# A change to a kernel

A Trainium2 kernel in raw Bass. Each change is traced through the code before it is run; then its result is given, and at the end why.

## The inputs

From the reference program:

~~~python
kernel_name = 'mk_prb_d1_jaxref_r8_f1d0d9'
~~~

The reference program's inputs, by name, type and shape:

~~~text
L0_attn_hidden_states: float32 [8, 256, 256]
L0_attn_w_qkvz: float32 [256, 12288]
L0_attn_w_ba: float32 [256, 64]
L0_attn_conv_w: float32 [8192, 1, 4]
L0_attn_dt_bias: float32 [32]
L0_attn_A_log: float32 [32]
L0_attn_norm_w: float32 [128]
L0_attn_w_out: float32 [4096, 256]
L0_ffn_W_up: float32 [1024, 256]
L0_ffn_b_up: float32 [1024]
L0_ffn_W_down: float32 [128, 1024]
L0_ffn_b_down: float32 [128]
L0_ffn_W_q: float32 [1024, 128]
L0_ffn_keys: float32 [8, 45, 2, 64]
L0_ffn_down_embed: float32 [2048, 128]
L0_ffn_up_embed: float32 [2048, 256]
~~~

## The kernel

This version passes the check below. Parts that the changes do not touch are left out, as marked.

~~~python
from contextlib import ExitStack
import numpy as np
import concourse.bass as bass
from concourse import mybir
F32 = mybir.dt.float32
U32 = mybir.dt.uint32
ALU = mybir.AluOpType
ACT = mybir.ActivationFunctionType
AX_X = mybir.AxisListType.X
P = 128
D = 256
KD = D // P
TILES = 16
HEADS = 16
R = 2
VH = HEADS * R
TASKS = 8
PASSES = 64
U = 8
# ... lines 20 to 26 stand in the diff
BL = 16
NB = P // BL
# ... lines 29 to 35 stand in the diff
    def level(n):
        off = (p // (2 * n) == j // (2 * n)) & (p // n == j // n + 1)
        return np.eye(P) - off
    eye = np.broadcast_to(np.eye(BL).reshape(1, BL * BL), (P, BL * BL))
# ... lines 40 to 44 left out
def program(nc, x, wkq, wvz, ckq, cvv, woh, wba, dtb, alog, nw, wup, bup, wdn, bdn, wq, keys, table, consts, out):
    ctx = ExitStack()
    with ctx:
        def sb(name, shape, dt=F32):
            return ctx.enter_context(nc.sbuf_tensor(name, shape, dt))
        def sem(name):
            return ctx.enter_context(nc.semaphore(name))
        ps = ctx.enter_context(nc.psum_tensor("ps", [P, 8, 512], F32))
        cst = sb("cst", [P, NC * P + 16])
        acc = sb("acc", [P, TILES, D])
        xnT = sb("xnT", [P, KD, TILES * P])
        idx_all = sb("idx_all", [P, TILES, EH * K], U32)
        prob_all = sb("prob_all", [P, TILES, EH * K])
        h2_all = sb("h2_all", [P, TILES, P])
        gates = sb("gates", [P, 4, TILES, VH])
        ones = sb("ones", [P, 16])
        powers = sb("powers", [P, 16])
        nwc = sb("nwc", [P, 1])
        def mask(c, n=1):
            m = cst[:, c * P:(c + 1) * P]
            return m if n == 1 else m.unsqueeze(1).broadcast_to([P, n, P])
# ... lines 66 to 71 stand in the diff
        arrived = sem("arrived")
        go = sem("go")
        passed = sem("passed")
        s_ones = sem("s_ones")
        zeroed = sem("zeroed")
        resumed = sem("resumed")
        gathered = sem("gathered")
        WT = P * P + P
        whole = nc.dram_tensor("whole", (3, TASKS * WT), F32, kind="Internal").ap()
        def matrices(s, g=None):
            w = whole[s].rearrange("(t e) -> t e", e=WT)[:, 0:P * P].rearrange("t (p c) -> p t c", p=P)
            return w if g is None else w[:, 4 * g:4 * g + 4, :]
# ... lines 84 to 96 stand in the diff
        block = ctx.enter_context(nc.Block())
        class Step:
            def __init__(self, eng, s):
                self.eng, self.s, self.n = eng, s, 0
            def did(self, ins):
                ins.then_inc(self.s, 1)
                self.n += 1
                return self.n
            def wait(self, n=None):
                self.eng.wait_ge(self.s, self.n if n is None else n)
        per = dict(proj_t=6, diff_t=2, kk_t=2, ss_t=2, e_t=6, x_t=4, xt_t=6, v_t=3, y0_t=1, yt_t=2, s_t=1, o0_t=1, ks_t=2,
# ... lines 108 to 110 left out
                   gn_p=1, gm_p=2, rms_p=1, y_p=2, pick_p=1, norm_p=1, mt_p=2, w_vz=32, xb_in=16, wo_in=16, w_kq=32,
                   blocks_out=32, blocks_in=16, inv_out=32, inv_in=64)
        place = {"u": 0}
        def at(name, n):
            return place["u"] * per[name] + n
        def last(name, n=None):
            return (place["u"] - 1) * per[name] + (per[name] if n is None else n)
        def end_pass(eng, n):
            eng.drain().then_inc(arrived, 1)
            eng.wait_ge(go, n + 1)
            eng.sem_inc(resumed)
        route = ExitStack()
        def rb(name, shape, dt=F32):
            return route.enter_context(nc.sbuf_tensor(name, shape, dt))
        N = 4 * P
        wup_sb = rb("wup_sb", [P, KD, C])
        wdn_sb = rb("wdn_sb", [P, C // P, P])
        wq_sb = rb("wq_sb", [P, 8 * P])
        bup_sb = rb("bup_sb", [P, C // P])
        bdn_sb = rb("bdn_sb", [P, 1])
        wba_sb = rb("wba_sb", [P, KD, 2 * VH])
# ... lines 132 to 142 stand in the diff
        qTg = rb("qTg", [P, 8, N])
        sim = rb("sim", [P, 4, 16 * NK])
        top = rb("top", [P, 16, K])
        topi = rb("topi", [P, 16 * K], U32)
        topf = rb("topf", [P, 16, K])
        grid = rb("grid", [P, EH, K * K])
        sc = rb("sc", [P, 4, EH, K])
# ... lines 150 to 154 left out
        ex = rb("ex", [P, 4 * EH, K])
        den = rb("den", [P, 4 * EH])
        gt = [rb(f"gt{i}", [P, TILES, VH]) for i in range(6)]
        aexp = rb("aexp", [P, VH])
        route.close()
        Wkq = sb("Wkq", [P, KD, 2 * P])
        Wvz = sb("Wvz", [P, KD, 4 * P])
        cwkq = sb("cwkq", [P, 2, 4])
# ... lines 163 to 191 left out
        E = sb("E", [P, TASKS, P])
# ... lines 193 to 195 left out
        S = sb("S", [P, 2, R * P])
# ... lines 197 to 207 left out
        KCH, QCH = 0, 1
# ... lines 209 to 213 left out
        def _(sp):
            tiles = x.rearrange("(t p) d -> p t d", p=P)
            for ready, loads in (
# ... lines 217 to 224 stand in the diff
            sp.wait_ge(s_ones, 2)
            for half in range(2):
                for a in range(2):
                    sp.dma_start(keys_sb[64 * a:64 * a + 64, 4 * half:4 * half + 4, NK * a:NK * a + NK],
                                 keys[half, :, a::2, :]).then_inc(loaded, 16)
            def clear(n):
# ... lines 231 to 239 stand in the diff
                if place["u"]:
                    sp.wait_ge(sm["proj_t"], last("proj_t"))
                    sp.wait_ge(sm["conv_v"], last("conv_v"))
                    sp.wait_ge(sm["out_t"], last("out_t"))
                sp.dma_start(Wvz[:, :, :], wvz[bass.ds(f % HEADS, 1), :, :, :].rearrange("a p k c -> p (a k) c")).then_inc(sm["w_vz"], 16)
                sp.dma_start(cwv[:, :, :], cvv[bass.ds(f % HEADS, 1), :, :, :].rearrange("a p k c -> p (a k) c")).then_inc(sm["w_vz"], 16)
                sp.dma_start(xb[:, :, :], xnT[:, :, bass.ds((f // HEADS) * N, N)]).then_inc(sm["xb_in"], 16)
                if b is not None:
                    load_wo((b + HEADS - 1) % HEADS)
                for g in range(2):
                    sp.wait_ge(sm["at_v"], at("at_v", g + 1))
                    sp.dma_start(matrices(0, g), AT2[nx][:, 4 * g:4 * g + 4, :]).then_inc(sm["blocks_out"], 16)
# ... lines 252 to 258 stand in the diff
                sp.wait_ge(sm["inv_out"], at("inv_out", 32))
                if b is not None:
                    sp.wait_ge(sm["xt_t"], at("xt_t", 2))
                for g in range(2):
                    for s, dst in enumerate((X16, XT16)):
                        sp.dma_start(dst[:, 4 * g:4 * g + 4, :], matrices(1 + s, g)).then_inc(sm["inv_in"], 16)
                sp.wait_ge(sm["inv_in"], at("inv_in", 64))
                sp.wait_ge(sm["w_kq"], at("w_kq", 32))
                sp.wait_ge(sm["w_vz"], at("w_vz", 32))
# ... lines 268 to 284 stand in the diff
                    it = U * group + u
                    one_pass((it + 1) % PASSES, 1 - u % 2, it)
                clear(group + FIRST)
            place["u"] = 0
            load_wo(HEADS - 1)
            o = out.rearrange("(t p) d -> p t d", p=P)
            sp.dma_start(o[:, 0:TILES - 4, :], acc[:, 0:TILES - 4, :]).then_inc(s_out, 16)
            for b in range(2):
                t = TILES - 4 + 2 * b
                sp.wait_ge(sm["acc_v"], at("acc_v", b + 1))
                sp.dma_start(o[:, t:t + 2, :], acc[:, t:t + 2, :]).then_inc(s_out, 16)
            sp.wait_ge(sm["wo_in"], at("wo_in", 16))
            sp.wait_ge(s_out, 48)
# ... lines 298 to 355 stand in the diff
                    for a in range(4 * g, 4 * g + 4):
                        done = pe.transpose(ps[:, 2 + g, (a % 4) * P:(a % 4 + 1) * P], xg[:, a, :], ident)
                    done.then_inc(sm["yt_t"], 1)
            def finish_out(g):
                pe.wait_ge(sm["wo_in"], at("wo_in", 16))
                pe.wait_ge(sm["yT_s"], at("yT_s", g + 1))
                for c in range(2):
                    for r in range(R):
                        done = mm(ps[:, 2 + g, c * D:(c + 1) * D], yT[:, task(g, c, r), :], wo[:, r, :],
                                  start=r == 0, stop=r == R - 1)
                done.then_inc(sm["out_t"], 1)
            def one_pass(f, nx, back):
# ... lines 368 to 370 left out
                def projection(u):
                    bank = (7, 6, 7, 6, 7, 6)[u]
                    if u < 4:
                        w = Wkq[:, :, u * P:(u + 1) * P] if u < 2 else Wvz[:, :, (u - 2) * P:(u - 1) * P]
                        for k in range(KD):
                            done = mm(ps[:, bank, :], w[:, k, :], xnT[:, k, bass.ds(pn * N, N)], start=k == 0, stop=k == KD - 1)
                    else:
                        for t in range(2 * (u - 4), 2 * (u - 4) + 2):
                            for k in range(KD):
                                done = mm(ps[:, bank, (t % 2) * 256:(t % 2) * 256 + 256], xb[:, k, t * P:(t + 1) * P],
                                          Wvz[:, k, 2 * P:4 * P], start=k == 0, stop=k == KD - 1)
                    done.then_inc(sm["proj_t"], 1)
                def differences(g):
                    mm(ps[:, 7 - g, :], mask(C_GT), gm[:, 4 * g:4 * g + 4, :].rearrange("p a i -> p (a i)"),
                       start=True, stop=True).then_inc(sm["diff_t"], 1)
                def products(w, bank):
                    pe.wait_ge(sm["silu_s"], at("silu_s", w + 1))
                    for t in range(4):
                        done = mm(ps[:, bank, t * P:(t + 1) * P], qkv[:, KCH, t * P:(t + 1) * P],
                                  qkv[:, w, t * P:(t + 1) * P], start=True, stop=True)
                    done.then_inc(sm["kk_t"], 1)
                def squares(w, bank):
                    pe.wait_ge(sm["sq_s"], at("sq_s", w + 1))
                    for t in range(4):
                        done = mm(ps[:, bank, t:t + 1], sq[:, w, t * P:(t + 1) * P], ones[:, 0:1], start=True, stop=True)
                    done.then_inc(sm["ss_t"], 1)
                def level_E(lv):
                    src = X16 if lv == 0 else X
                    for g in range(2):
                        if lv:
                            pe.wait_ge(sm["x_s"], at("x_s", 2 * (lv - 1) + g + 1))
                        for a in range(4 * g, 4 * g + 4):
                            done = mm(ps[:, g, (a % 4) * P:(a % 4 + 1) * P], AT_b[:, a, :], src[:, a, :], start=True, stop=True)
                        done.then_inc(sm["e_t"], 1)
                def level_X(lv, g):
# ... lines 406 to 411 left out
                    if lv < len(LEVELS) - 1:
                        for a in range(4 * g, 4 * g + 4):
                            done = mm(ps[:, 2 + g, (a % 4) * P:(a % 4 + 1) * P], src[:, a, :], E[:, a, :], start=True, stop=True)
                        done.then_inc(sm["x_t"], 1)
# ... lines 416 to 419 left out
                    for a in range(4 * g, 4 * g + 4):
                        done = mm(ps[:, 4 + g, (a % 4) * P:(a % 4 + 1) * P], E[:, a, :], src[:, a, :], start=True, stop=True)
                    done.then_inc(sm["xt_t"], 1)
                def four(bank, c, lhs, rhs):
                    for b in range(2):
                        for r in range(R):
                            a, o = task(b, c, r), (2 * b + r) * P
# ... lines 427 to 432 stand in the diff
                    pe.wait_ge(sm["z_s"], last("z_s", 1))
                differences(0)
                if place["u"]:
                    pe.wait_ge(sm["z_s"], last("z_s"))
                differences(1)
# ... lines 438 to 442 left out
                if place["u"]:
                    pe.wait_ge(sm["w_kq"], last("w_kq"))
# ... lines 445 to 456 left out
                if back:
# ... lines 458 to 460 left out
                    for t in range(4):
                        for r in range(R):
                            o = ((t % 2) * R + r) * P
                            done = pe.transpose(ps[:, 2 + t // 2, o:o + P], qkv_b[:, 2 + r, t * P:(t + 1) * P], ident)
# ... lines 465 to 467 left out
                    for b in range(2):
                        done = pe.transpose(ps[:, 0, b * P:(b + 1) * P], qkv_b[:, KCH, 2 * b * P:(2 * b + 1) * P], ident)
# ... lines 470 to 487 left out
                if back:
                    pe.wait_ge(sm["ys0_v"], at("ys0_v", 2))
                    four(0, 0, lambda b, r, a: Kd[:, b, r, :], Y).then_inc(sm["s_t"], 1)
                    if place["u"]:
                        pe.wait_ge(sm["mt_p"], last("mt_p"))
# ... lines 493 to 497 left out
                if back:
                    pe.wait_ge(sm["S_s"], at("S_s", 1))
                    for w, bank in ((KCH, 1), (QCH, 5)):
                        for b in range(2):
                            t = 2 * b + 1
                            done = mm(ps[:, bank, b * 256:b * 256 + 256], qkv_b[:, w, t * P:(t + 1) * P], S[:, b, :], start=True, stop=True)
                        done.then_inc(sm["ks_t"], 1)
# ... lines 505 to 509 left out
                if back:
                    pe.wait_ge(sm["ys1_v"], at("ys1_v", 2))
# ... lines 512 to 518 stand in the diff
                    one_pass((U * group + u + 1) % PASSES, 1 - u % 2, True)
                end_pass(pe, group + FIRST)
            place["u"] = 0
            finish_transposes()
            finish_out(0)
            finish_out(1)
# ... lines 525 to 567 stand in the diff
                        a = task(b, c, r)
                        A(yT[:, a, :], xg[:, a, :], ACT.Square, accum_out=sumsq[:, a:a + 1]).then_inc(sm["sumsq_s"], 1)
            def finish():
                for g in range(2):
                    act.wait_ge(sm["yt_t"], at("yt_t", g + 1))
                    A(yT[:, 4 * g:4 * g + 4, :], ps[:, 2 + g, :].rearrange("p (a i) -> p a i", a=4), ACT.Copy, scale=nwc[:, 0:1]).then_inc(sm["yT_s"], 1)
            def one_pass(nx, back):
                qkv, z = qkv2[nx], z2[nx]
# ... lines 576 to 581 stand in the diff
                        act.wait_ge(sm["conv_v"], at("conv_v", u - 1))
                    elif place["u"]:
                        act.wait_ge(sm["conv_v"], last("conv_v", u + 3))
                    bank = (7, 6, 7, 6)[u]
                    w = cwkq[:, u, 3:4] if u < 2 else cwv[:, u - 2, 3:4]
                    A(raw[:, u % 2, :], ps[:, bank, :], ACT.Copy).then_inc(sm["tap_s"], 1)
                    A(qkv[:, u, :], ps[:, bank, :], ACT.Copy, scale=w).then_inc(sm["tap_s"], 1)
                def silu(u):
                    act.wait_ge(sm["conv_v"], at("conv_v", u + 1))
                    A(qkv[:, u, :], qkv[:, u, :], ACT.Silu).then_inc(sm["silu_s"], 1)
                    if u < 2:
                        act.wait_ge(sm["silu_s"], at("silu_s", u + 1))
                        A(sq[:, u, :], qkv[:, u, :], ACT.Square).then_inc(sm["sq_s"], 1)
                def silu_z(n):
                    act.wait_ge(sm["proj_t"], at("proj_t", 5 + n))
                    A(z[:, 2 * n:2 * n + 2, :], ps[:, 7 - n, :].rearrange("p (t c) -> p t c", t=2), ACT.Silu).then_inc(sm["z_s"], 1)
# ... lines 598 to 605 left out
                if place["u"]:
                    act.wait_ge(sm["mt_p"], last("mt_p"))
# ... lines 608 to 634 left out
                if back:
# ... lines 636 to 641 left out
                    for b in range(2):
                        for r in range(R):
                            a = task(b, 0, r)
                            A(Kd[:, b, r, :], ps[:, 0, b * P:(b + 1) * P], ACT.Copy, scale=cols_b[:, 2, a:a + 1]).then_inc(sm["rv_s"], 1)
# ... lines 646 to 651 left out
                if back:
                    act.wait_ge(sm["s_t"], at("s_t", 1))
                    A(S[:, :, :], ps[:, 0, :].rearrange("p (b d) -> p b d", b=2), ACT.Copy).then_inc(sm["S_s"], 1)
                silu(2)
                silu_z(0)
                if back:
                    act.wait_ge(sm["ks_t"], at("ks_t", 2))
                    for b in range(2):
                        for r in range(R):
                            a = task(b, 1, r)
                            A(QS[:, b, r * P:(r + 1) * P], ps[:, 5, (2 * b + r) * P:(2 * b + r + 1) * P], ACT.Copy,
                              scale=cols_b[:, 1, a:a + 1]).then_inc(sm["qs_s"], 1)
                    act.wait_ge(sm["out_t"], at("out_t", 2))
                    act.wait_ge(sm["xg_v"], at("xg_v", 4))
                    squares(0)
# ... lines 667 to 673 stand in the diff
                    one_pass(1 - u % 2, True)
                end_pass(act, group + FIRST)
# ... lines 676 to 678 left out
            finish()
        @block.gpsimd
# ... lines 681 to 697 stand in the diff
                pool.wait_ge(sm["rms_p"], at("rms_p", 1))
                for g in range(2):
                    pool.tensor_tensor(xg[:, 4 * g:4 * g + 4, :], xg[:, 4 * g:4 * g + 4, :],
                                       rms[:, 4 * g:4 * g + 4].unsqueeze(2).broadcast_to([P, 4, P]), ALU.mult).then_inc(sm["y_p"], 1)
            def gate_sums(f, calls=1):
                pool.tensor_copy(gn[:, :].rearrange("p (t r) -> p t r", t=4),
                                 gates[:, 3, bass.ds(4 * (f // HEADS), 4), bass.ds(R * (f % HEADS), R)]).then_inc(sm["gn_p"], 1)
                pool.wait_ge(sm["gn_p"], at("gn_p", calls))
                for g in range(2):
                    pool.tensor_tensor(gm[:, 4 * g:4 * g + 4, :], mask(C_LE, 4),
                                       gn[:, 4 * g:4 * g + 4].unsqueeze(2).broadcast_to([P, 4, P]), ALU.mult).then_inc(sm["gm_p"], 1)
            def picks(f):
                pool.tensor_copy(pick[:, :], idx_all[:, bass.ds(f // 4, 1), bass.ds((f % 4) * 16, 16)].rearrange("p a c -> p (a c)"))\
                    .then_inc(sm["pick_p"], 1)
            def gather(k0):
                pool.wait_ge(sm["pick_p"], at("pick_p", 1))
                for k in range(k0, k0 + K // 2):
                    for s in range(2):
                        m = K * s + k
                        pool.indirect_dma_start(rows[:, m, :], None, table[:, :],
                                                bass.IndirectOffsetOnAxis(ap=pick[:, m:m + 1], axis=0)).then_inc(gathered, 16)
            def one_pass(f, nx, n):
# ... lines 720 to 725 left out
                pool.tensor_copy(xr[:, :, :].rearrange("n j i -> n (j i)"), cst[0:NB * TASKS, C_EYE * P:(C_EYE + 2) * P]).then_inc(sm["zero_p"], 1)
# ... lines 727 to 733 left out
                if n is not None:
                    finish()
                    pool.wait_ge(sm["mix_v"], at("mix_v", 1))
                gather(K // 2)
                pool.wait_ge(sm["ssk_v"], at("ssk_v", 2))
                pool.tensor_tensor(norm2[nx][:, :], ss[:, :, :].rearrange("p w t -> p (w t)"), both, ALU.pow).then_inc(sm["norm_p"], 1)
                pool.wait_ge(sm["exp_done"], at("exp_done", 2))
                pool.wait_ge(sm["kq_v"], at("kq_v", 1))
                for g in range(2):
                    pool.tensor_tensor(MT2[nx][:, 4 * g:4 * g + 4, :].rearrange("p (t r) i -> p t r i", r=R),
                                       kq[:, 2 * g:2 * g + 2, :].unsqueeze(2).broadcast_to([P, 2, R, P]),
                                       DT[:, 4 * g:4 * g + 4, :].rearrange("p (t r) i -> p t r i", r=R), ALU.mult).then_inc(sm["mt_p"], 1)
# ... lines 746 to 750 left out
            pool.memset(QS[:, :, :], 0.0).then_inc(zeroed, 1)
            pool.memset(z2[1][:, :, :], 0.0).then_inc(zeroed, 1)
# ... lines 753 to 759 stand in the diff
                    it = U * group + u
                    one_pass((it + 1) % PASSES, 1 - u % 2, it)
                end_pass(pool, group + FIRST)
            place["u"] = 0
            finish()
            pool.wait_ge(gathered, 256 * (PASSES + 1))
        @block.vector
# ... lines 767 to 774 stand in the diff
                st.wait()
                for a in range(16):
                    ins = V.max_index(topi[:, K * a:K * a + K], top[:, a, :], sims[a])
                    if a == 15:
                        ins.then_inc(sm["sim_v"], 1)
                    else:
                        st.did(ins)
                st.did(V.tensor_tensor(grid[:, :, :].rearrange("p h (a b) -> p h a b", a=K),
# ... lines 783 to 789 stand in the diff
                st.wait()
                for h in range(EH):
                    st.did(V.max_index(pk[:, K * h:K * h + K], sc[:, t, h, :], grid[:, h, :]))
                st.wait()
                st.did(V.tensor_scalar(pki[:, 0, :], pk[:, :], 3, None, ALU.logical_shift_right))
                st.did(V.tensor_scalar(pki[:, 1, :], pk[:, :], 7, None, ALU.bitwise_and))
                st.wait()
                st.did(V.tensor_copy(pkf[:, :, :], pki[:, :, :]))
                st.wait()
                for s in range(2):
                    st.did(V.tensor_tensor(hot[:, s, :, :], iota8.unsqueeze(1).broadcast_to([P, EH * K, K]),
                                           pkf[:, s, :].unsqueeze(2).broadcast_to([P, EH * K, K]), ALU.is_equal))
                st.wait()
                for s in range(2):
                    v = hot[:, s, :, :].rearrange("p (h k) m -> p h k m", h=EH)
                    st.did(V.tensor_tensor(v, v, topf[:, EH * s:EH * s + EH, :].unsqueeze(2).broadcast_to([P, EH, K, K]), ALU.mult))
                st.wait()
# ... lines 807 to 855 stand in the diff
            st.wait()
            st.did(V.tensor_tensor(s, e, pl, ALU.mult))
            st.wait()
            st.did(V.tensor_tensor(s2, s, s, ALU.mult))
            st.wait()
            st.did(V.tensor_scalar(pl, s2, 1.0 / 15, None, ALU.mult))
            for n in (13, 11, 9, 7, 5, 3):
                st.wait()
                st.did(V.scalar_tensor_tensor(out=pl, in0=pl, scalar=1.0 / n, in1=s2, op0=ALU.add, op1=ALU.mult))
            st.did(V.tensor_scalar(av, av, 0.0, None, ALU.max))
            st.wait()
            st.did(V.scalar_tensor_tensor(out=pl, in0=pl, scalar=1.0, in1=s, op0=ALU.add, op1=ALU.mult))
            st.wait()
            st.did(V.scalar_tensor_tensor(out=pl, in0=pl, scalar=2.0, in1=av, op0=ALU.mult, op1=ALU.add))
            st.wait()
            st.did(V.tensor_tensor(pl, pl, aexp[:, :].unsqueeze(1).broadcast_to([P, TILES, VH]), ALU.mult))
            st.wait()
            st.did(V.tensor_scalar(pl, pl, 1e19, None, ALU.min))
# ... lines 874 to 884 stand in the diff
            def add_outputs(last_p):
                for b in range(2):
                    dve.wait_ge(sm["out_t"], at("out_t", b + 1))
                    o = acc[:, bass.ds(4 * last_p + 2 * b, 2), :].rearrange("p a d -> p (a d)")
                    V.tensor_tensor(o, o, ps[:, 2 + b, :], ALU.add).then_inc(sm["acc_v"], 1)
            def gated(c, src, rq, z):
                for b in range(2):
                    t = 2 * b + c
                    V.scalar_tensor_tensor(out=xg[:, R * t:R * t + R, :].rearrange("p r d -> p (r d)"), in0=src[:, b * 256:b * 256 + 256],
                                           scalar=rq[:, t:t + 1], in1=z[:, t, :], op0=ALU.mult, op1=ALU.mult).then_inc(sm["xg_v"], 1)
            def second_outputs(st, nx):
                qs = QS[:, :, :].rearrange("p b d -> p (b d)")
                st.did(V.tensor_tensor(qs, ps[:, 4, :], qs, ALU.add))
                st.wait()
                gated(1, qs, rq2[nx], z2[nx])
            def one_pass(nx, n, st):
                back = n is not None
# ... lines 902 to 1011 left out
                    V.tensor_tensor(total, mix[:, 0, :], mix[:, 1, :], ALU.add).then_inc(sm["mix_v"], 1)
# ... lines 1013 to 1015 left out
                def scaled_y(c, bank, ready, done):
                    dve.wait_ge(sm[ready], at(ready, 1))
                    for b in range(2):
                        a = task(b, c, 0)
                        V.tensor_tensor(Y[:, a:a + R, :], ps[:, bank, b * 256:b * 256 + 256].rearrange("p (r d) -> p r d", r=R),
                                        scol_b[:, a:a + R].unsqueeze(2).broadcast_to([P, R, P]), ALU.mult).then_inc(sm[done], 1)
# ... lines 1022 to 1029 left out
                st.wait()
# ... lines 1031 to 1033 left out
                if back:
                    dve.wait_ge(sm["ks_t"], at("ks_t", 1))
                    for b in range(2):
                        for r in range(R):
                            a = task(b, 1, r)
                            V.scalar_tensor_tensor(out=RV[:, a, :], in0=ps[:, 1, (2 * b + r) * P:(2 * b + r + 1) * P], scalar=neg_b[:, a:a + 1],
                                                   in1=RV[:, a, :], op0=ALU.mult, op1=ALU.add).then_inc(sm["r1_v"], 1)
                for d in (1, 2):
                    tap(3, d)
                if back:
                    scaled_y(1, 0, "y1_t", "ys1_v")
                tap(3, 3)
                if back:
# ... lines 1047 to 1053 stand in the diff
                    place["u"] = u
                    one_pass(1 - u % 2, U * group + u, st)
                end_pass(dve, group + FIRST)
            place["u"] = 0
            second_outputs(Step(dve, sm["step_v"]), 1)
            mean_square()
            add_outputs(TILES // 4 - 1)
# ... lines 1061 to 1097 left out
~~~

## The check

Each version is built for the chip and then run in the instruction-level simulator with its race detector on. The run must end, and the outputs must be finite and agree with the reference within bounds. A version can fail by a data race, a semaphore race, a deadlock, NaN or inf, wrong values, a read of memory that it has not written, or a refusal by the build. The simulator fills memory that was never written with NaN and refuses most reads of bytes that still belong to an earlier tile.

## Change 1, to the kernel above

~~~diff
--- before.py
+++ after.py
@@ -20,7 +20,7 @@
 GROUPS = 4
 C = 1024
 EH = 8
-LOADS = 16 * 11
+LOADS = 16 * 10
 NK = 45
 K = 8
 ROW = P + D
@@ -29,7 +29,7 @@
 LEVELS = [16, 32, 64]
 C_ID, C_LE, C_GT, C_SU, C_EYE, C_MS = 0, 1, 2, 3, 4, 6
 NC = C_MS + len(LEVELS)
-FIRST = GROUPS + 2
+FIRST = 2
 def constants():
     i = np.arange(P)
     p, j = i[:, None], i[None, :]
@@ -66,6 +66,8 @@
         ident = mask(C_ID)
         iota8 = cst[:, NC * P:NC * P + 8]
         loaded_x = sem("loaded_x")
+        loaded_rest = sem("loaded_rest")
+        loaded_kq = sem("loaded_kq")
         loaded_up = sem("loaded_up")
         loaded = sem("loaded")
         s_out = sem("s_out")
@@ -84,13 +86,14 @@
         def diagonal(s):
             w = whole[s]
             return bass.AP(tensor=w.tensor, offset=w.offset, ap=[[BL * P + BL, TASKS * NB], [P, BL], [1, BL]])
-        names = ("stat_v rstd_p xn_v xT_t xT_s xTc_v ba_t ba_s up_t up_s h2_t h2_v q_t q_s sim_t sim_s "
+        names = ("stat_v rstd_p xn_v xT_t xT_s ba_t ba_s up_t up_s h2_t q_t q_s sim_t sim_s "
                  "tr_t tr_s step_v sc_v exp_s "
                  "w_kq w_vz wo_in xb_in blocks_out blocks_in inv_out inv_in "
                  "diff_t exp_done kk_t ss_t v_t e_t x_t xt_t proj_t y0_t s_t o0_t ks_t y1_t o1_t "
                  "yt_t out_t silu_s sq_s rv_s x_s xt_s tap_s z_s S_s qs_s sumsq_s yT_s "
                  "km_v kq_v ssk_v s_v at_v e_v conv_v ys0_v r1_v ys1_v xg_v acc_v rms_v elim_v dot_v "
-                 "gn_p gm_p cols_p pick_p norm_p mt_p rms_p y_p zero_p scal_step silu_e sim_v mix_v").split()
+                 "gn_p gm_p cols_p pick_p norm_p mt_p rms_p y_p zero_p scal_step silu_e sim_v mix_v "
+                 "h2_s gate_v gate_s").split()
         sm = {n: sem(n) for n in names}
         nums = [s.num for s in sm.values()]
         assert nums == list(range(nums[0], nums[0] + len(nums)))
@@ -132,11 +135,10 @@
         keys_sb = rb("keys_sb", [P, 8, 2 * NK])
         dt_sb = rb("dt_sb", [P, VH])
         alog_sb = rb("alog_sb", [P, VH])
-        stat = rb("stat", [P, 4, 6])
-        mv = rb("mv", [P, 4, 2])
-        rstd = rb("rstd", [P, 4])
-        xn = rb("xn", [P, 4, D])
-        xTg = rb("xTg", [P, KD, N])
+        stat = rb("stat", [P, TILES, 6])
+        mv = rb("mv", [P, TILES, 2])
+        rstd = rb("rstd", [P, TILES])
+        xn = rb("xn", [P, TILES, D])
         ba_all = rb("ba_all", [P, TILES, 2 * VH])
         hT = rb("hT", [P, C // P, N])
         h2T = rb("h2T", [P, N])
@@ -217,8 +219,9 @@
                     (loaded_x, ((acc[:, 0:4, :], tiles[:, 0:4, :]), (cst[:, :], consts))),
                     (loaded_up, ((wup_sb[:, :, :], wup.rearrange("(k p) c -> p k c", p=P)), (bup_sb[:, :], bup),
                                  (wba_sb[:, :, :], wba.rearrange("(k p) c -> p k c", p=P)))),
+                    (loaded_rest, ((acc[:, 4:TILES, :], tiles[:, 4:TILES, :]),)),
                     (loaded, ((bdn_sb[:, :], bdn), (wdn_sb[:, :, :], wdn.rearrange("(k p) c -> p k c", p=P)), (wq_sb[:, :], wq),
-                              (acc[:, 4:TILES, :], tiles[:, 4:TILES, :]), (dt_sb[:, :], dtb.partition_broadcast(P)),
+                              (dt_sb[:, :], dtb.partition_broadcast(P)),
                               (alog_sb[:, :], alog.partition_broadcast(P)), (nwc[:, :], nw)))):
                 for dst, src in loads:
                     sp.dma_start(dst, src).then_inc(ready, 16)
@@ -231,9 +234,9 @@
                 sp.wait_ge(arrived, 4 * n + 4)
                 sp.sem_inc(passed)
                 sp.sem_clear(range(nums[0], nums[-1] + 1)).then_inc(go, 1)
-            def load_kq(h):
-                sp.dma_start(Wkq[:, :, :], wkq[bass.ds(h, 1), :, :, :].rearrange("a p k c -> p (a k) c")).then_inc(sm["w_kq"], 16)
-                sp.dma_start(cwkq[:, :, :], ckq[bass.ds(h, 1), :, :, :].rearrange("a p k c -> p (a k) c")).then_inc(sm["w_kq"], 16)
+            def load_kq(h, ready):
+                sp.dma_start(Wkq[:, :, :], wkq[bass.ds(h, 1), :, :, :].rearrange("a p k c -> p (a k) c")).then_inc(ready, 16)
+                sp.dma_start(cwkq[:, :, :], ckq[bass.ds(h, 1), :, :, :].rearrange("a p k c -> p (a k) c")).then_inc(ready, 16)
             def load_wo(h):
                 sp.dma_start(wo[:, :, :], woh[bass.ds(h, 1), :, :, :].rearrange("a p k c -> p (a k) c")).then_inc(sm["wo_in"], 16)
             def one_pass(f, nx, b):
@@ -252,7 +255,7 @@
                 sp.wait_ge(sm["blocks_out"], at("blocks_out", 32))
                 sp.dma_start(bk[:, :, :], diagonal(0)).then_inc(sm["blocks_in"], 16)
                 sp.wait_ge(sm["conv_v"], at("conv_v", 2))
-                load_kq(((f + 1) % PASSES) % HEADS)
+                load_kq(((f + 1) % PASSES) % HEADS, sm["w_kq"])
                 sp.wait_ge(sm["elim_v"], at("elim_v", 1))
                 for s, src in enumerate((xr, xrT)):
                     sp.dma_start(diagonal(1 + s), src[:, :, :]).then_inc(sm["inv_out"], 16)
@@ -268,17 +271,14 @@
                 sp.wait_ge(sm["xb_in"], at("xb_in", 16))
                 if b is not None:
                     sp.wait_ge(sm["wo_in"], at("wo_in", 16))
-            with sp.Fori(0, GROUPS) as g:
-                clear(g)
-            load_kq(0)
-            sp.wait_ge(sm["w_kq"], at("w_kq", 32))
-            clear(GROUPS)
+            clear(0)
+            load_kq(0, loaded_kq)
             sp.wait_ge(zeroed, 2)
             for s, src in enumerate((X16, XT16)):
                 sp.dma_start(matrices(1 + s), src[:, :, :]).then_inc(loaded, 16)
             sp.wait_ge(loaded, LOADS + 32)
             one_pass(0, 0, None)
-            clear(GROUPS + 1)
+            clear(1)
             with sp.Fori(0, PASSES // U) as group:
                 for u in range(U):
                     place["u"] = u
@@ -298,58 +298,76 @@
         @block.tensor
         def _(pe):
             mm = pe.matmul
-            pe.wait_ge(loaded_x, 32)
-            with pe.Fori(0, GROUPS) as g:
-                pe.wait_ge(sm["xn_v"], 4)
+            def turn(g):
+                pe.wait_ge(sm["xn_v"], 4 * g + 4)
+                if g:
+                    pe.wait_ge(sm["xT_s"], 2 * g)
                 for k in range(KD):
                     for t in range(4):
-                        done = pe.transpose(ps[:, k, t * P:(t + 1) * P], xn[:, t, k * P:(k + 1) * P], ident)
+                        done = pe.transpose(ps[:, k, t * P:(t + 1) * P], xn[:, 4 * g + t, k * P:(k + 1) * P], ident)
                     done.then_inc(sm["xT_t"], 1)
-                pe.wait_ge(sm["xT_s"], 2)
-                pe.wait_ge(loaded_up, 48)
-                for t in range(4):
-                    for k in range(KD):
-                        done = mm(ps[:, 2, t * 64:t * 64 + 64], xTg[:, k, t * P:(t + 1) * P], wba_sb[:, k, :],
-                                  start=k == 0, stop=k == KD - 1)
-                done.then_inc(sm["ba_t"], 1)
+            def up(g):
+                pe.wait_ge(sm["xT_s"], 2 * g + 2)
                 for c in range(8):
                     if c >= 2:
-                        pe.wait_ge(sm["up_s"], c - 1)
+                        pe.wait_ge(sm["up_s"], 8 * g + c - 1)
                     for k in range(KD):
-                        done = mm(ps[:, 3 + c % 2, :], wup_sb[:, k, c * P:(c + 1) * P], xTg[:, k, :],
+                        done = mm(ps[:, 3 + c % 2, :], wup_sb[:, k, c * P:(c + 1) * P], xnT[:, k, N * g:N * g + N],
                                   start=k == 0, stop=k == KD - 1)
                     done.then_inc(sm["up_t"], 1)
-                pe.wait_ge(loaded, LOADS)
-                pe.wait_ge(s_ones, 2)
+            def down_and_query(g):
                 for c in range(8):
-                    pe.wait_ge(sm["up_s"], c + 1)
+                    pe.wait_ge(sm["up_s"], 8 * g + c + 1)
                     done = mm(ps[:, 5, :], wdn_sb[:, c, :], hT[:, c, :], start=c == 0, stop=c == 7)
                 done.then_inc(sm["h2_t"], 1)
-                pe.wait_ge(sm["h2_v"], 1)
+                pe.wait_ge(sm["h2_s"], g + 1)
                 for j in range(8):
                     if j >= 2:
-                        pe.wait_ge(sm["q_s"], j - 1)
+                        pe.wait_ge(sm["q_s"], 8 * g + j - 1)
                     mm(ps[:, 3 + j % 2, :], wq_sb[:, j * P:(j + 1) * P], h2T[:, :], start=True, stop=True)\
                         .then_inc(sm["q_t"], 1)
-                pe.wait_ge(sm["ba_s"], 1)
+                if g:
+                    pe.wait_ge(sm["tr_s"], g)
                 for t in range(4):
                     done = pe.transpose(ps[:, 2, t * P:(t + 1) * P], h2T[:, t * P:(t + 1) * P], ident)
                 done.then_inc(sm["tr_t"], 1)
-                pe.wait_ge(sm["q_s"], 8)
+            def similarities(g):
+                pe.wait_ge(sm["q_s"], 8 * g + 8)
                 for t in range(4):
-                    if t:
-                        pe.wait_ge(sm["sim_s"], 2 * t)
+                    if g or t:
+                        pe.wait_ge(sm["sim_s"], 8 * g + 2 * t)
                     for j in range(8):
                         done = mm(ps[:, 6 + j // 4, (j % 4) * 90:(j % 4) * 90 + 90], qTg[:, j, t * P:(t + 1) * P],
                                   keys_sb[:, j, :], start=True, stop=True)
                         if j % 4 == 3:
                             done.then_inc(sm["sim_t"], 1)
-                end_pass(pe, g)
-            pe.wait_ge(sm["sc_v"], 1)
+            pe.wait_ge(loaded_x, 32)
+            turn(0)
+            pe.wait_ge(loaded_up, 48)
+            up(0)
+            for g in range(1, GROUPS):
+                turn(g)
+            pe.wait_ge(sm["xT_s"], 2 * GROUPS)
+            for t in range(TILES):
+                for k in range(KD):
+                    done = mm(ps[:, t // 8, (t % 8) * 64:(t % 8) * 64 + 64], xnT[:, k, t * P:(t + 1) * P], wba_sb[:, k, :],
+                              start=k == 0, stop=k == KD - 1)
+                if t % 8 == 7:
+                    done.then_inc(sm["ba_t"], 1)
+            pe.wait_ge(loaded, LOADS)
+            pe.wait_ge(s_ones, 2)
+            down_and_query(0)
+            similarities(0)
+            pe.wait_ge(sm["ba_s"], 2)
+            pe.wait_ge(sm["gate_v"], 2)
             gall = gates[:, 3, :, :].rearrange("p t v -> p (t v)")
             mm(ps[:, 0, :], mask(C_LE), gall, start=True, stop=True).then_inc(sm["x_t"], 1)
             mm(ps[:, 1, :], mask(C_GT), gall, start=True, stop=True).then_inc(sm["x_t"], 1)
-            end_pass(pe, GROUPS)
+            for g in range(1, GROUPS):
+                up(g)
+                down_and_query(g)
+                similarities(g)
+            end_pass(pe, 0)
             def finish_transposes():
                 for g in range(2):
                     pe.wait_ge(sm["y_p"], at("y_p", g + 1))
@@ -427,6 +445,7 @@
                             done = mm(ps[:, bank, o:o + P], lhs(b, r, a), rhs[:, a, :], start=True, stop=True)
                     return done
                 if not back:
+                    pe.wait_ge(loaded_kq, 32)
                     pe.wait_ge(sm["gm_p"], at("gm_p", 2))
                 if place["u"]:
                     pe.wait_ge(sm["gm_p"], last("gm_p"))
@@ -512,7 +531,7 @@
                     pe.wait_ge(sm["xg_v"], at("xg_v", 4))
                     four(4, 1, lambda b, r, a: MT_b[:, a, :], Y).then_inc(sm["o1_t"], 1)
             one_pass(0, 0, False)
-            end_pass(pe, GROUPS + 1)
+            end_pass(pe, 1)
             with pe.Fori(0, PASSES // U) as group:
                 for u in range(U):
                     place["u"] = u
@@ -525,43 +544,69 @@
         @block.scalar
         def _(act):
             A = act.activation
+            def take_turned(g):
+                for k in range(KD):
+                    act.wait_ge(sm["xT_t"], 2 * g + k + 1)
+                    A(xnT[:, k, N * g:N * g + N], ps[:, k, :], ACT.Copy).then_inc(sm["xT_s"], 1)
+            def take_up(g):
+                if g:
+                    act.wait_ge(sm["h2_t"], g)
+                for c in range(8):
+                    act.wait_ge(sm["up_t"], 8 * g + c + 1)
+                    A(hT[:, c, :], ps[:, 3 + c % 2, :], ACT.Silu, bias=bup_sb[:, c:c + 1]).then_inc(sm["up_s"], 1)
+            def take_hidden(g):
+                act.wait_ge(sm["h2_t"], g + 1)
+                if g:
+                    act.wait_ge(sm["tr_t"], g)
+                A(h2T[:, :], ps[:, 5, :], ACT.Identity, bias=bdn_sb[:, 0:1]).then_inc(sm["h2_s"], 1)
+            def take_query(g):
+                if g:
+                    act.wait_ge(sm["sim_t"], 8 * g)
+                for j in range(8):
+                    act.wait_ge(sm["q_t"], 8 * g + j + 1)
+                    A(qTg[:, j, :], ps[:, 3 + j % 2, :], ACT.Copy).then_inc(sm["q_s"], 1)
+                act.wait_ge(sm["tr_t"], g + 1)
+                A(h2_all[:, 4 * g:4 * g + 4, :], ps[:, 2, :].rearrange("p (t c) -> p t c", t=4), ACT.Copy).then_inc(sm["tr_s"], 1)
+            def take_similarities(g):
+                for t in range(4):
+                    if g:
+                        act.wait_ge(sm["sim_v"], 4 * (g - 1) + t + 1)
+                    for hf in range(2):
+                        act.wait_ge(sm["sim_t"], 8 * g + 2 * t + hf + 1)
+                        A(sim[:, t, hf * 360:hf * 360 + 360], ps[:, 6 + hf, 0:360], ACT.Copy).then_inc(sm["sim_s"], 1)
+            def exponentials(g):
+                act.wait_ge(sm["sc_v"], g + 1)
+                A(ex[:, :, :], ex[:, :, :], ACT.Exp).then_inc(sm["exp_s"], 1)
             act.wait_ge(loaded_up, 48)
-            with act.Fori(0, GROUPS) as g:
-                for k in range(KD):
-                    act.wait_ge(sm["xT_t"], k + 1)
-                    A(xTg[:, k, :], ps[:, k, :], ACT.Copy).then_inc(sm["xT_s"], 1)
-                act.wait_ge(sm["ba_t"], 1)
-                A(ba_all[:, bass.ds(4 * g, 4), :], ps[:, 2, 0:256].rearrange("p (t c) -> p t c", t=4), ACT.Copy)\
-                    .then_inc(sm["ba_s"], 1)
-                for c in range(8):
-                    act.wait_ge(sm["up_t"], c + 1)
-                    A(hT[:, c, :], ps[:, 3 + c % 2, :], ACT.Silu, bias=bup_sb[:, c:c + 1]).then_inc(sm["up_s"], 1)
-                for j in range(8):
-                    act.wait_ge(sm["q_t"], j + 1)
-                    A(qTg[:, j, :], ps[:, 3 + j % 2, :], ACT.Copy).then_inc(sm["q_s"], 1)
-                act.wait_ge(sm["tr_t"], 1)
-                A(h2_all[:, bass.ds(4 * g, 4), :], ps[:, 2, :].rearrange("p (t c) -> p t c", t=4), ACT.Copy).then_inc(sm["tr_s"], 1)
-                for t in range(4):
-                    act.wait_ge(sm["sim_v"], t + 1)
-                    for hf in range(2):
-                        act.wait_ge(sm["sim_t"], 2 * t + hf + 1)
-                        A(sim[:, t, hf * 360:hf * 360 + 360], ps[:, 6 + hf, 0:360], ACT.Copy).then_inc(sm["sim_s"], 1)
-                act.wait_ge(sm["sc_v"], 1)
-                A(ex[:, :, :], ex[:, :, :], ACT.Exp).then_inc(sm["exp_s"], 1)
-                end_pass(act, g)
+            take_turned(0)
+            take_up(0)
+            for g in range(1, GROUPS):
+                take_turned(g)
+            for h in range(2):
+                act.wait_ge(sm["ba_t"], h + 1)
+                A(ba_all[:, 8 * h:8 * h + 8, :], ps[:, h, :].rearrange("p (t c) -> p t c", t=8), ACT.Copy).then_inc(sm["ba_s"], 1)
+            act.wait_ge(sm["ba_s"], 2)
+            A(gates[:, 0, :, :], ba_all[:, :, 0:VH], ACT.Sigmoid)
             act.wait_ge(loaded, LOADS)
-            A(gates[:, 0, :, :], ba_all[:, :, 0:VH], ACT.Sigmoid)
-            act.wait_ge(sm["step_v"], 2)
+            take_hidden(0)
+            act.wait_ge(sm["gate_v"], 1)
             A(gt[1][:, :, :], gt[0][:, :, :], ACT.Abs).then_inc(sm["scal_step"], 1)
             act.wait_ge(sm["scal_step"], 1)
-            A(gt[2][:, :, :], gt[1][:, :, :], ACT.Exp, scale=-1.0).then_inc(sm["exp_s"], 1)
-            A(aexp[:, :], alog_sb[:, :], ACT.Exp, scale=0.5).then_inc(sm["exp_s"], 1)
+            A(gt[2][:, :, :], gt[1][:, :, :], ACT.Exp, scale=-1.0).then_inc(sm["gate_s"], 1)
+            A(aexp[:, :], alog_sb[:, :], ACT.Exp, scale=0.5).then_inc(sm["gate_s"], 1)
+            take_query(0)
+            take_similarities(0)
             for k in range(2):
                 act.wait_ge(sm["x_t"], k + 1)
                 A(gates[:, 1 + k, :, :], ps[:, k, :].rearrange("p (t v) -> p t v", t=TILES), ACT.Exp)
-            act.wait_ge(sm["sc_v"], 2)
-            A(ex[:, :, :], ex[:, :, :], ACT.Exp).then_inc(sm["exp_s"], 1)
-            end_pass(act, GROUPS)
+            for g in range(1, GROUPS):
+                take_up(g)
+                take_hidden(g)
+                take_query(g)
+                take_similarities(g)
+                exponentials(g - 1)
+            exponentials(GROUPS - 1)
+            end_pass(act, 0)
             def squares(c):
                 for b in range(2):
                     for r in range(R):
@@ -576,6 +621,8 @@
                 knorm_b, cols_b = knorm2[1 - nx], cols2[1 - nx]
                 def take(u):
                     act.wait_ge(sm["proj_t"], at("proj_t", u + 1))
+                    if u == 0 and not back:
+                        act.wait_ge(loaded_kq, 32)
                     if u == 2:
                         act.wait_ge(sm["w_vz"], at("w_vz", 32))
                     if u >= 2:
@@ -667,7 +714,7 @@
                 silu(3)
                 silu_z(1)
             one_pass(0, False)
-            end_pass(act, GROUPS + 1)
+            end_pass(act, 1)
             with act.Fori(0, PASSES // U) as group:
                 for u in range(U):
                     place["u"] = u
@@ -681,17 +728,15 @@
         def _(pool):
             pool.memset(ones[:, :], 1.0).then_inc(s_ones, 1)
             pool.memset(keys_sb[:, :, :], 0.0).then_inc(s_ones, 1)
-            pool.memset(sim[:, :, :], 0.0).then_inc(s_ones, 1)
             pool.memset(powers[:, 0:12], -0.5).then_inc(s_ones, 1)
             pool.memset(powers[:, 12:16], 0.5).then_inc(s_ones, 1)
-            pool.wait_ge(s_ones, 5)
+            pool.wait_ge(s_ones, 4)
             minus_half, both = powers[:, 0:8], powers[:, 8:16]
             pool.wait_ge(loaded_x, 32)
-            with pool.Fori(0, GROUPS) as g:
-                pool.wait_ge(sm["stat_v"], 1)
-                pool.tensor_tensor(rstd[:, :], rstd[:, :], minus_half[:, 0:4], ALU.pow).then_inc(sm["rstd_p"], 1)
-                end_pass(pool, g)
-            end_pass(pool, GROUPS)
+            for k, (a, b) in enumerate(((0, 4), (4, TILES))):
+                pool.wait_ge(sm["stat_v"], k + 1)
+                pool.tensor_tensor(rstd[:, a:b], rstd[:, a:b], powers[:, 0:b - a], ALU.pow).then_inc(sm["rstd_p"], 1)
+            end_pass(pool, 0)
             def finish():
                 pool.wait_ge(sm["rms_v"], at("rms_v", 1))
                 pool.tensor_tensor(rms[:, :], rms[:, :], minus_half, ALU.pow).then_inc(sm["rms_p"], 1)
@@ -753,7 +798,7 @@
             pool.memset(norm2[1][:, :], 0.0).then_inc(zeroed, 1)
             pool.wait_ge(zeroed, 7)
             one_pass(0, 0, None)
-            end_pass(pool, GROUPS + 1)
+            end_pass(pool, 1)
             with pool.Fori(0, PASSES // U) as group:
                 for u in range(U):
                     place["u"] = u
@@ -767,8 +812,10 @@
         def _(dve):
             V = dve
             dve.wait_ge(loaded_x, 32)
-            dve.wait_ge(s_ones, 5)
-            def search(st, tile, t):
+            dve.wait_ge(s_ones, 4)
+            def search(st, tile):
+                t = tile % 4
+                dve.wait_ge(sm["sim_s"], 2 * tile + 2)
                 sims = [sim[:, t, NK * a:NK * a + NK] for a in range(16)]
                 for a in range(16):
                     st.did(V.max(top[:, a, :], sims[a]))
@@ -783,7 +830,7 @@
                                        top[:, 0:EH, :].unsqueeze(3).broadcast_to([P, EH, K, K]),
                                        top[:, EH:16, :].unsqueeze(2).broadcast_to([P, EH, K, K]), ALU.add))
                 st.wait()
-                dve.wait_ge(sm["sim_v"], t + 1)
+                dve.wait_ge(sm["sim_v"], tile + 1)
                 st.did(V.tensor_copy(topf[:, :, :].rearrange("p a k -> p (a k)"), topi[:, :]))
                 for h in range(EH):
                     st.did(V.max(sc[:, t, h, :], grid[:, h, :]))
@@ -807,49 +854,39 @@
                 st.did(V.tensor_reduce(ij[:, :, :].rearrange("p s m -> p (s m)"),
                                        hot[:, :, :, :].rearrange("p s m k -> p (s m) k"), AX_X, ALU.add))
                 st.wait()
-                st.did(V.scalar_tensor_tensor(out=idx_all[:, bass.ds(tile, 1), :].rearrange("p a k -> p (a k)"),
+                st.did(V.scalar_tensor_tensor(out=idx_all[:, tile, :],
                                               in0=ij[:, 0, :], scalar=float(NK), in1=ij[:, 1, :], op0=ALU.mult, op1=ALU.add))
-            def weights(st, first, exp_n):
+            def differences(st):
                 scv = sc[:, :, :, :].rearrange("p t h k -> p (t h) k")
                 V.tensor_tensor(ex[:, :, :], scv, scv[:, :, 0:1].broadcast_to([P, 4 * EH, K]), ALU.subtract).then_inc(sm["sc_v"], 1)
-                dve.wait_ge(sm["exp_s"], exp_n)
+            def weights(st, g):
+                dve.wait_ge(sm["exp_s"], g + 1)
                 st.did(V.tensor_reduce(den[:, :], ex[:, :, :], AX_X, ALU.add))
                 st.wait()
                 st.did(V.reciprocal(den[:, :], den[:, :]))
                 st.wait()
-                V.tensor_tensor(prob_all[:, bass.ds(first, 4), :].rearrange("p t (h k) -> p (t h) k", h=EH), ex[:, :, :],
-                                den[:, :].unsqueeze(2).broadcast_to([P, 4 * EH, K]), ALU.mult)
-            with dve.Fori(0, GROUPS) as g:
-                st = Step(dve, sm["step_v"])
-                for t in range(4):
-                    st.did(V.bn_stats(stat[:, t, :], acc[:, bass.ds(4 * g + t, 1), :].rearrange("p a d -> p (a d)")))
-                st.wait()
-                for t in range(4):
+                st.did(V.tensor_tensor(prob_all[:, 4 * g:4 * g + 4, :].rearrange("p t (h k) -> p (t h) k", h=EH), ex[:, :, :],
+                                       den[:, :].unsqueeze(2).broadcast_to([P, 4 * EH, K]), ALU.mult))
+            st = Step(dve, sm["step_v"])
+            for n, (a, b) in enumerate(((0, 4), (4, TILES))):
+                dve.wait_ge(loaded_rest if n else loaded_x, 16 if n else 32)
+                for t in range(a, b):
+                    st.did(V.bn_stats(stat[:, t, :], acc[:, t, :]))
+                st.wait()
+                for t in range(a, b):
                     st.did(V.bn_aggr(mv[:, t, :], stat[:, t, :]))
                 st.wait()
-                V.tensor_scalar(rstd[:, :], mv[:, :, 1], 1e-5, None, ALU.add).then_inc(sm["stat_v"], 1)
-                dve.wait_ge(sm["rstd_p"], 1)
-                for t in range(4):
-                    V.tensor_scalar(xn[:, t, :], acc[:, bass.ds(4 * g + t, 1), :].rearrange("p a d -> p (a d)"), mv[:, t, 0:1], rstd[:, t:t + 1],
-                                    ALU.subtract, ALU.mult).then_inc(sm["xn_v"], 1)
-                for k in range(KD):
-                    dve.wait_ge(sm["xT_s"], k + 1)
-                    V.tensor_copy(xnT[:, k, bass.ds(N * g, N)], xTg[:, k, :]).then_inc(sm["xTc_v"], 1)
-                before = (g + GROUPS - 1) % GROUPS
-                for t in range(2):
-                    search(st, 4 * before + t, t)
-                dve.wait_ge(loaded, LOADS)
-                dve.wait_ge(sm["h2_t"], 1)
-                V.tensor_scalar(h2T[:, :], ps[:, 5, :], bdn_sb[:, 0:1], None, ALU.add).then_inc(sm["h2_v"], 1)
-                for t in range(2, 4):
-                    search(st, 4 * before + t, t)
-                weights(st, 4 * before, 1)
-                end_pass(dve, g)
-            st = Step(dve, sm["step_v"])
+                V.tensor_scalar(rstd[:, a:b], mv[:, a:b, 1], 1e-5, None, ALU.add).then_inc(sm["stat_v"], 1)
+                dve.wait_ge(sm["rstd_p"], n + 1)
+                for t in range(a, b):
+                    V.tensor_scalar(xn[:, t, :], acc[:, t, :], mv[:, t, 0:1], rstd[:, t:t + 1], ALU.subtract, ALU.mult).then_inc(sm["xn_v"], 1)
             av, e, s, s2, pl = gt[0][:, :, :], gt[2][:, :, :], gt[3][:, :, :], gt[4][:, :, :], gt[5][:, :, :]
+            dve.wait_ge(loaded, LOADS)
             st.did(V.tensor_scalar(alog_sb[:, :], alog_sb[:, :], 88.0, None, ALU.min))
-            st.did(V.tensor_tensor(av, ba_all[:, :, VH:2 * VH], dt_sb[:, :].unsqueeze(1).broadcast_to([P, TILES, VH]), ALU.add))
-            dve.wait_ge(sm["exp_s"], 2)
+            st.wait()
+            dve.wait_ge(sm["ba_s"], 2)
+            V.tensor_tensor(av, ba_all[:, :, VH:2 * VH], dt_sb[:, :].unsqueeze(1).broadcast_to([P, TILES, VH]), ALU.add).then_inc(sm["gate_v"], 1)
+            dve.wait_ge(sm["gate_s"], 2)
             st.did(V.tensor_scalar(s2, e, 2.0, None, ALU.add))
             st.wait()
             st.did(V.reciprocal(pl, s2))
@@ -874,11 +911,16 @@
             st.wait()
             st.did(V.tensor_tensor(pl, pl, aexp[:, :].unsqueeze(1).broadcast_to([P, TILES, VH]), ALU.mult))
             st.wait()
-            V.tensor_scalar(gates[:, 3, :, :], pl, -1.0, -120.0, ALU.mult, ALU.max).then_inc(sm["sc_v"], 1)
-            for t in range(4):
-                search(st, TILES - 4 + t, t)
-            weights(st, TILES - 4, 3)
-            end_pass(dve, GROUPS)
+            V.tensor_scalar(gates[:, 3, :, :], pl, -1.0, -120.0, ALU.mult, ALU.max).then_inc(sm["gate_v"], 1)
+            for g in range(GROUPS):
+                for t in range(4):
+                    search(st, 4 * g + t)
+                    if g and t == 0:
+                        weights(st, g - 1)
+                st.wait()
+                differences(st)
+            weights(st, GROUPS - 1)
+            end_pass(dve, 0)
             def mean_square():
                 dve.wait_ge(sm["sumsq_s"], at("sumsq_s", 4))
                 V.tensor_scalar(rms[:, :], sumsq[:, :], 1.0 / P, 1e-6, ALU.mult, ALU.add).then_inc(sm["rms_v"], 1)
@@ -1047,7 +1089,7 @@
                     add_outputs(((n + PASSES - 1) % PASSES) // HEADS)
             V.tensor_scalar(ps[:, 4, :], mask(C_ID, 4), 0.0, None, ALU.mult)
             one_pass(0, None, Step(dve, sm["step_v"]))
-            end_pass(dve, GROUPS + 1)
+            end_pass(dve, 1)
             with dve.Fori(0, PASSES // U) as group:
                 st = Step(dve, sm["step_v"])
                 for u in range(U):
~~~

### Trace

1. The diff in order.
- `LOADS` goes 11 to 10 transfers, and `FIRST` becomes 2.
- `loaded_rest` and `loaded_kq` are new, outside the cleared range. `xTc_v` and `h2_v` go; `h2_s`, `gate_v` and `gate_s` come.
- `stat`, `mv`, `rstd` and `xn` grow to TILES, and `xTg` goes.
- SP: `acc[:, 4:TILES]` signals `loaded_rest`; the first `load_kq` follows `clear(0)` and signals `loaded_kq`.
- PE: the group loop is unrolled into turn, up, down_and_query and similarities. `ba` moves to banks 0 and 1.
- ACT: matching take functions; h2T is now made on ACT from bank 5.
- Pool: the `sim` memset goes, and `pow` runs on two spans.
- DVE: statistics in two batches, gates before searches, and `differences`/`weights` staggered.

2. Constants. The `loaded` list holds bdn, wdn, wq, dt, alog and nw, which is 6, plus 4 key transfers: 10, matching `LOADS`. `loaded_up` still has 3 (48), and `loaded_rest` 1 (16). Each engine calls `end_pass` with 0, 1, then group+2. SP calls `clear` with the same numbers: arrived 4, 8, 12, and go 1, 2, 3. They agree.

3. Space. Growth is stat 288, mv 96, rstd 48 and xn 12288, less xTg 4096: +8624 bytes. Permanent buffers sum to 62148. The printed route buffers come to about 105.6 KB, and the hidden index buffers, sized by their use, to about 5.9 KB. The total of the permanent and route buffers is near 174 KB, against 208 KiB usable in the Trainium skill's SBUF page. Ample.

4. Statistics. DVE waits `loaded_x` 32 for tiles 0..3 and `loaded_rest` 16 for 4..15. `bn_stats`, `st.wait()`, `bn_aggr`, `st.wait()` close both read-after-writes. Pool waits `stat_v` 1, then 2, and uses `powers[:, 0:4]` and `powers[:, 0:12]`. Is the second all -0.5? The memset covers 0:12 exactly, and the four s_ones increments match the wait of 4. DVE resumes at `rstd_p` 1 and 2. `xn_v` ends at 16, which `turn(3)` awaits as 4*3+4.

5. Banks 0 and 1. `turn(0)` writes them; `turn(1)` waits `xT_s` 2, `turn(3)` waits 6, and `ba` waits 8. Every ACT read therefore precedes the rewrite. For ba, t=0..7 fill 8*64=512 columns of bank 0, and t=8..15 bank 1. Each k pair finishes before the next start clears the bank's bits, so no open partial sum is lost. ACT reads bank h after `ba_t` h+1. The gate matmuls rewrite both banks after `ba_s` 2.

6. Banks 3 and 4. In `up(0)`, c=2 waits up_s 1 and c=7 waits 6. For `up(1)`, c=0 has no local wait: could it hit the query reads of group 0? `similarities(0)` already waited `q_s` 8, so no. Query j=0 of group g follows `up_s` 8g+8; j=2 of group 2 waits q_s 17, which covers j=0.

7. Bank 5, hT and h2T. ACT reads bank 5 after `h2_t` g+1. PE waits `h2_s` g+1 before queries, hence before the next down product. `take_up(1)` waits `h2_t` 1 before overwriting hT. `take_hidden(1)` waits `tr_t` 1, after the queries and transposes on PE, whose matmuls complete in program order according to the Trainium skill's TensorE page. bdn_sb is covered by ACT's `loaded` wait. A ScalarE read of PSUM with a [P,1] bias is legal. Bank 2 has only the h2 transposes, guarded by `tr_s` g.

8. Banks 6 and 7, qTg and sim. `take_query(g)` waits `sim_t` 8g. PE waits `sim_s` 8g+2t before each pair: group 1, t=0 waits 8, and group 3, t=3 waits 30. ACT waits `sim_v` 4(g-1)+t+1 before rewriting sim slot t; for g=3, t=3 that is 12, the last search of group 2. Is removing the sim memset safe? `search` waits `sim_s` 2*tile+2, and two writes of 360 fill all 720 columns.

9. Gates. alog is clamped, `st.wait()`, then av signals `gate_v` 1. ACT waits it, so both av and alog are ready for Abs and Exp. DVE waits `gate_s` 2 before using e and aexp, and before changing av in place. Abs has completed by then through `scal_step`. `gate_v` 2 follows the write of gates[3], and PE waits it.

10. Can the new order cycle? PE reaches `similarities(0)` needing h2_s, q_s and sim_s, but no gate_v. ACT's `take_hidden(0)` needs h2_t 1, then gate_v 1. DVE gives that after ba_s 2, which ACT issued earlier. ACT next serves query and similarities 0, then awaits x_t; PE waits gate_v 2, and DVE needs only gate_s 2. No cycle there. Later, `take_similarities(1)` needs sim_v 1..4, all in group 0's searches. `exponentials(0)` needs sc_v 1, after those searches. DVE's `search(4)` needs sim_s 10, and then `weights(0)` needs exp_s 1. ACT reaches that exponential without anything from group 1's searches. The last trip needs sc_v 4, then exp_s 4. It ends.

11. ex, sc and den. `weights(g-1)` now uses `st.did` on the final product. The searches and the `st.wait()` before `differences` put that read of ex before the rewrite. sc slot 3 is written before the same wait. After `differences(g)`, the next search rewrites sc slot 0 only after several waits on later DVE work; the DVE queue is strict FIFO in the skill, so the earlier read is over. ACT's in-place Exp sits between sc_v and exp_s.

12. Step 9 left gates[0] open: the Sigmoid carries no increment. Its readers come in passes, after ACT's drain in `end_pass`. That holds for gates[1] and gates[2] too.

13. First Wkq and cwkq. They reuse route memory, and their transfer starts after `arrived` 4 from drained engines. PE waits `loaded_kq` 32 before `differences(0)`, ahead of the projections. ACT waits it in `take(0)` before reading cwkq. The DVE tap lines are left out; the raw input they scale is signalled by `tap_s`, after ACT's wait. The next `load_kq` follows conv_v 2 and signals `sm["w_kq"]`, awaited at 32 before `clear(1)`. `loaded_kq` is never cleared, so no late increment crosses a clear.

14. No fault follows from the printed lines. The riskiest new access is the ACT rewrite of sim slots while DVE still searches the preceding group; `act.wait_ge(sm["sim_v"], 4 * (g - 1) + t + 1)` closes it. Next is the first weight load after the reset, closed by `loaded_kq`. The forecast is that the build, the race detector and the comparison all accept this version, with a small remainder for the hidden tap and buffer lines.

Verdict before the run: it passes the check (chance of passing: 90 in 100).

### Result

The version passed the check. It also gave the right result on a Trainium2 chip.

## Why change 1 passed

A near version failed with a semaphore race:

~~~text
SemaphoreRace: SP (I-75) increments semaphore 103:loaded from 192 to 208 and is not ordered after PE (I-1102)'s wait for it >= 192, which can be met by SP (I-72) (incremented it to 176), SP (I-73) (incremented it to 192) and also by SP (I-73) (incremented it to 192) and this update: on hardware the wait may pass after either.
~~~

From that version to this one:

~~~diff
--- before.py
+++ after.py
@@ -68,4 +68,5 @@
         loaded_x = sem("loaded_x")
         loaded_rest = sem("loaded_rest")
+        loaded_kq = sem("loaded_kq")
         loaded_up = sem("loaded_up")
         loaded = sem("loaded")
@@ -272,9 +273,9 @@
                     sp.wait_ge(sm["wo_in"], at("wo_in", 16))
             clear(0)
-            load_kq(0, loaded)
+            load_kq(0, loaded_kq)
             sp.wait_ge(zeroed, 2)
             for s, src in enumerate((X16, XT16)):
                 sp.dma_start(matrices(1 + s), src[:, :, :]).then_inc(loaded, 16)
-            sp.wait_ge(loaded, LOADS + 64)
+            sp.wait_ge(loaded, LOADS + 32)
             one_pass(0, 0, None)
             clear(1)
@@ -445,5 +446,5 @@
                     return done
                 if not back:
-                    pe.wait_ge(loaded, LOADS + 32)
+                    pe.wait_ge(loaded_kq, 32)
                     pe.wait_ge(sm["gm_p"], at("gm_p", 2))
                 if place["u"]:
@@ -622,5 +623,5 @@
                     act.wait_ge(sm["proj_t"], at("proj_t", u + 1))
                     if u == 0 and not back:
-                        act.wait_ge(loaded, LOADS + 32)
+                        act.wait_ge(loaded_kq, 32)
                     if u == 2:
                         act.wait_ge(sm["w_vz"], at("w_vz", 32))
~~~

The easiest place to break is the first key/query weight load, now issued after `clear(0)` with no SP wait for its completion before the stores of `X16` and `XT16` (SP waits only `zeroed` in between). `load_kq(0, loaded_kq)` gives that semaphore exactly two increments of 16. PE waits `pe.wait_ge(loaded_kq, 32)` before its first-pass matmuls, and ACT waits the same 32 before reading `cwkq`. So 32 can mean only that both loads landed. `loaded_kq` is outside the cleared range.

In the near version those loads and the two stores all incremented `loaded`, and PE waited `LOADS + 32` = 160 + 32 = 192. The message shows I-72 and I-73 reaching 176 and 192 (likely the two weight loads), and I-75 going from 192 to 208 (likely the first store). It says the wait may pass after either. The rule comes from the message. The Trainium skill's DMA page gives the chip side: completion is not FIFO per issuing engine, and transfers in flight on one semaphore can fill each other's count. A store could then stand in for an unfinished weight load.

What remains on `loaded` is safe. Every wait for `LOADS` = 160 on PE, ACT and DVE precedes `end_pass(..., 0)`. The stores follow `clear(0)`, which waits `arrived` 4. SP alone then waits for the full `LOADS + 32` = 192.

The trace in hindsight. The forecast was right. Step 13 decided it for the near fault: it found `loaded_kq` awaited at 32 by PE and by ACT before use, and never cleared. It did not say that the `X16` and `XT16` stores still increment `loaded`, nor why a shared semaphore would be unsafe, so the real risk was closed without its reason. Step 14 ranked the `sim` rewrite first; the code closes it as stated. Steps 12 and 13 touch left-out lines (the readers of `gates` in the passes, the DVE tap), and the space total of step 3 used a guess for the hidden index buffers. The run settles that the build takes the sizes and that the simulator meets no race or wrong value there; the chip gave the right result.

To carry over. When a load is moved so that it is in flight beside other transfers, check that each semaphore wait equals the sum of exactly the increments it must cover, with no other transfer on that semaphore able to supply part of the count before the wait passes.
